# A change to a kernel

A Trainium2 kernel in raw Bass. Each change is traced through the code before it is run; then its result is given, and at the end why.

## The inputs

From the reference program:

~~~python
kernel_name = 'mk_gnn_preln_d4_gnn_r64_845fe5'
~~~

The reference program's inputs, by name, type and shape:

~~~text
x: float32 [100000, 32]
src: int32 [25000]
dst: int32 [25000]
edge_attr_32: float32 [25000, 32]
edge_attr_4: float32 [25000, 4]
edge_type_8: int32 [25000]
L0_gnn_W_l_in: float32 [64, 32]
L0_gnn_b_l_in: float32 [64]
L0_gnn_W_r_in: float32 [64, 32]
L0_gnn_W_l_out: float32 [32, 64]
L0_gnn_b_l_out: float32 [32]
L0_gnn_W_r_out: float32 [32, 64]
L1_gnn_W1: float32 [32, 128]
L1_gnn_b1: float32 [128]
L1_gnn_W2: float32 [128, 128]
L1_gnn_b2: float32 [128]
L1_gnn_W3: float32 [128, 32]
L1_gnn_b3: float32 [32]
L2_gnn_lin0_w: float32 [32, 32]
L2_gnn_lin0_b: float32 [32]
L2_gnn_en1_w: float32 [128, 32]
L2_gnn_en1_b: float32 [128]
L2_gnn_en2_w: float32 [1024, 128]
L2_gnn_en2_b: float32 [1024]
L2_gnn_conv_bias: float32 [32]
L2_gnn_gru_wih: float32 [96, 32]
L2_gnn_gru_whh: float32 [96, 32]
L2_gnn_gru_bih: float32 [96]
L2_gnn_gru_bhh: float32 [96]
L3_gnn_W1: float32 [8, 4, 32, 32]
L3_gnn_b1: float32 [8, 4, 32]
L3_gnn_W2: float32 [8, 4, 32, 32]
L3_gnn_b2: float32 [8, 4, 32]
~~~

## The kernel

This version passes the check below. Parts that the changes do not touch are left out, as marked.

~~~python
from contextlib import ExitStack
import numpy as np
import concourse.bass as bass
from concourse import mybir
P = 128
W = 512
Q = W // P
T = 4
D = 32
H0 = 64
H1 = 128
R = 8
# ... lines 13 to 22 left out
SPACES = (0, 1)
S_, D_ = SPACES
MATS = ["ident", "center", "next_quarter", "prev_quarter"] + [f"spread{t}" for t in range(T)] + ["member_mean"]
WEIGHTS = (["l0_l0", "l0_l1", "l0_r0", "l0_r1", "l0_ol0", "l0_ol1", "l0_or0", "l0_or1"]
           + [f"w1_{t}" for t in range(T)] + ["w2"] + [f"w3_{t}" for t in range(T)]
           + ["lin0", "ir", "iz", "in", "hr", "hz", "hn", "en2b", "rel_b0", "rel_b1"])
BIASES = ["b_in", "b_out", "b1", "b2", "b3", "lin0_b", "en1_b", "conv_b", "ir", "iz", "in", "hr", "hz", "hn",
          "zero", "eps", "one", "two", "r", "z", "nr", "nz", "nn"]
NB_LOADED = BIASES.index("r")
SIGNALS = ("head xb ln_c ln_relu ln_sq ln_v ln_s ln_sd ln_r0 ln_a ln_b ln_y ln_r ln_t ln agg l0a l0b l0ra l0rb l0x l0y g c1a c1b c5r lin hn hs m gr gz ghn "
           "gin r z rh npre n u1 u2 mt hrm pr rd mf scan q_head q1 q1r qd q2 q3 q4 q5 q6 q7 "
           "b1 b1r bd bk bm b3 b3t b4 tab_end carry tab_sum tab_t tab_rm zz zt ztc rg rgm oh ob obt obc th "
           "of ot oc l0x_mm deg_sd deg_r ends_row ends_sd ends_r ends_bc ends_t ends_d scattered ehp eh wep weo").split()
SHARED = dict(
    b1="q1", b1r="q1r", bd="qd", bk="q2", bm="q3", b3="q4", b3t="q5", b4="q6",
    ends_row="q1", ends_sd="q1r", ends_r="qd", ends_bc="q2", ends_t="q3", ends_d="q4", deg_sd="q5", deg_r="q6",
    ehp="q1", eh="q1r", wep="q5", weo="q6",
    m="q_head", gin="qd", npre="q2", u1="q3", u2="q4",
    agg="q1", l0a="q2", l0b="qd", l0ra="q_head", l0rb="g", l0x="hs", l0x_mm="c1a", l0y="q3",
    c1b="q5", scattered="q1", zz="q5", zt="q6", ztc="q7", rg="q1", rgm="q1r", pr="q6", oh="c5r", ob="c1a", obt="hs", obc="g", th="lin",
# ... lines 43 to 48 stand in the diff
    m = {"ident": np.eye(P), "center": np.eye(P) - np.kron(np.eye(T), np.full((D, D), 1.0 / D))}
    m["member_mean"] = np.zeros((P, P))
    m["member_mean"][:, 0:T] = np.kron(np.eye(T), np.full((D, 1), 1.0 / D))
    m["next_quarter"] = np.eye(P, k=D)
    m["prev_quarter"] = np.eye(P, k=-D)
    for t in range(T):
        s = np.zeros((P, P))
        s[t * D, :] = 1.0
        m[f"spread{t}"] = s
    return np.stack([m[k] for k in MATS], 1).astype(np.float32)
class Pass:
    def __init__(self, before, uses):
        self.base, self.uses = dict(before), {}
        for (kind, u), use in uses.items():
            self.use(before, kind, u, *use)
    def use(self, before, kind, u, per, blocks):
        key = (SHARED.get(kind, kind), u)
        assert key not in self.uses, (kind, u)
        self.base[key], self.uses[key] = before.get(key, 0), (per, blocks)
        before[key] = self.base[key] + per * blocks
    def n(self, kind, u, i, sub=0):
        key = (SHARED.get(kind, kind), u)
        return i * self.uses[key][0] + (self.base[key] + sub)
    def last(self, kind, u):
        key = (SHARED.get(kind, kind), u)
        per, blocks = self.uses[key]
        return self.base[key] + per * blocks - 1
def halves(n):
    return ((n + 1) // 2, n // 2)
# ... lines 78 to 81 left out
def plan(EB, NP):
    before = {}
    out = {}
    def add(name, both="", s="", d="", times={}, blocks=(EB, EB), wide=False, gather=True, alternate=""):
        uses = {}
        for u, more in ((S_, s), (D_, d)):
            for k in (both + " " + more).split():
                uses[k, u] = (times.get(k, 1), blocks[u])
        for k in alternate.split():
            for par in (0, 1):
                uses[k, par] = (2, EB) if wide else (1, halves(EB)[par])
        out[name] = Pass(before, uses)
# ... lines 94 to 100 stand in the diff
                out[name].use(before, k, par, per, halves(EB)[par])
# ... lines 102 to 112 stand in the diff
    add("P0", "head xb st_x" + LN, s="scan")
    add("WE", "ehp eh wep weo", s="ld_ea", times={"ehp": 2, "eh": 2, "wep": 2 * Q, "weo": 2 * Q})
    add_tab("T0")
    add("P1", "head st_x ld_x agg l0a l0b l0ra l0rb l0x l0x_mm", s="l0y scan", alternate="ld_gs ld_gd")
    add_tab("T1")
    add("P2", "head xb st_x ld_x ld_d g" + LN, s="scan", alternate="ld_gs ld_gd")
    add_tab("T2")
    add("P3", "head ld_d c1a g", alternate="ld_gs ld_gd")
    n4 = tuple(T * h for h in halves(EB))
# ... lines 122 to 145 left out
def gnn_kernel(nc, ins, out):
    GE = ins["edge_attr_T"].shape[1]
    EC = GE // T
    EB = EC // W
# ... lines 150 to 156 left out
    def dram(name, shape, dt=F32):
        return nc.dram_tensor(name, shape, dt, kind="Internal").ap()
    table = dram("table", (1 + EC, P))
    table4 = dram("table4", (1 + EC, T, P))
    last_of = dram("last_of", (NODES, 2))
# ... lines 162 to 168 stand in the diff
        one = lambda name: ctx.enter_context(nc.semaphore(name))
        def sems(names, n=2):
            return {k: [ctx.enter_context(nc.semaphore(f"{k}{u}")) for u in range(n)] for k in names}
        sig = {k: [None, None] for k in SIGNALS}
        for k in SIGNALS:
            for u in (0, 1):
                if k not in SHARED and (k, u) in used:
# ... lines 176 to 182 stand in the diff
        s_const, s_idx, s_bd, s_start, s_slot, s_settled = one("s_const"), one("s_idx"), one("s_blockdiag"), one("s_start"), one("s_slot"), one("s_settled")
        s_set, s_pset, s_aset = one("s_set_dve"), one("s_set_pe"), one("s_set_act")
        s_table, s_nodes, s_scat, s_own, s_end4 = one("s_table"), one("s_nodes"), one("s_scat"), one("s_own"), one("s_end4")
# ... lines 186 to 188 left out
        first = sb("first", [P, EC], BF16)
        scan = sb("scan", [P, EC + 1])
        h = [sb(f"h{u}", [P, EC]) for u in SPACES]
        G = [[sb(f"gathered{k}{u}", [P, W])[:] for u in SPACES] for k in (0, 1)]
        w = [[sb(f"w{k}{u}", [P, W]) for u in SPACES] for k in range(5)]
        xb = [sb(f"x_block{u}", [P, W]) for u in SPACES]
        db = [sb(f"d_block{u}", [P, W]) for u in SPACES]
        blocks4 = sb("blocks4", [P, T, W])
        hb = [blocks4[:, u, :] for u in SPACES]
        hn = [blocks4[:, 2 + u, :] for u in SPACES]
# ... lines 199 to 205 stand in the diff
        Z = [ring[2][:, k * W:k * W + W] for k in (0, 1)]
        ZT = [ring[3][:, k * W:k * W + W] for k in (0, 1)]
        mats = sb("mats", [P, len(MATS), P])
        wts = sb("wts", [P, len(WEIGHTS), P])
        bias = sb("bias", [P, len(BIASES)])
# ... lines 211 to 230 left out
        ps = ctx.enter_context(nc.psum_tensor("ps", [P, 8, W], F32))
        pA, pB, pC, pD = ([ps[:, 4 * u + k, :] for u in SPACES] for k in range(4))
# ... lines 233 to 247 left out
            def n(self, q, kind, i, sub=0):
                return q.n(kind, self.u, i, 2 * sub + self.turn)
# ... lines 250 to 255 left out
            def n(self, q, kind, i, sub=0):
                return q.n(kind, self.u, i, sub)
        chains = [Chain(c) for c in range(CHAINS)]
        space = [Space(u) for u in SPACES]
        one_col = lambda name: bias[:, BIASES.index(name):BIASES.index(name) + 1]
        mat = {k: mats[:, i, :] for i, k in enumerate(MATS)}
        wt = {k: wts[:, i, :] for i, k in enumerate(WEIGHTS)}
        def settle(eng):
            eng.sem_inc(s_settled, 1)
        def ready(eng, kind, u, n):
            eng.wait_ge(sig[kind][u], n + 1 + CREDIT)
            if eng is nc.sync or eng is nc.gpsimd:
                settle(eng)
        def spent(eng, kind, u, n, depth=1):
            eng.wait_ge(sig[kind][u], n + 1 - depth + CREDIT)
            if eng is nc.sync or eng is nc.gpsimd:
                settle(eng)
        def landed(eng, kind, u, n):
            eng.wait_ge(dma[kind][u], 16 * (n + 1) if isinstance(n, int) else (n + 1) * 16)
            if eng is nc.sync or eng is nc.gpsimd:
                settle(eng)
        def stored(eng, kind, u, n):
            eng.wait_ge(dma[kind][u], 16 * (n + 1) if isinstance(n, int) else (n + 1) * 16)
            if eng is nc.sync or eng is nc.gpsimd:
                settle(eng)
        def sweep(eng, blocks, body):
            if blocks >= 2:
                with eng.Fori(0, blocks // 2) as j:
                    for par in (0, 1):
# ... lines 285 to 290 stand in the diff
            start()
            sweep(eng, EB - 1, lambda i, par, j: body(i, par, j, *ahead(par, j)))
            last(EB - 1, (EB - 1) % 2, (EB - 1) // 2)
        def col(i):
            return bass.ts(i, W)
        def blk(t, i):
            return t[:, bass.ts(i, W)]
# ... lines 298 to 300 left out
        def pass_over(eng, name):
            for u in SPACES:
                if end_of[name][u]:
                    ready(eng, end_of[name][u], u, p_[name].last(end_of[name][u], u))
        block = ctx.enter_context(nc.Block())
        @block.sync
        def _(sp):
            for kind in SIGNALS:
                for u in (0, 1):
                    if kind not in SHARED and sig[kind][u]:
                        sp.sem_inc(sig[kind][u], CREDIT)
            at = 0
            for kind in STORES:
                for x in dma[kind]:
                    sp.dma_start(prime[at:at + 1, :], ins["mats"][at:at + 1, 0, :]).then_inc(x, 16)
                    at += 1
            for t in range(T):
                part = slice(t * D, t * D + D)
                sp.dma_start(h[0][part, :].bitcast(I32), ins["dst_fm"][t:t + 1, :].to_broadcast([D, EC])).then_inc(s_bd, 16)
                sp.dma_start(h[1][part, :].bitcast(I32), ins["dst_before_fm"][t:t + 1, :].to_broadcast([D, EC])).then_inc(s_bd, 16)
            for dst, name in ((mats, "mats"), (bias[:, 0:NB_LOADED], "biases"), (wts, "weights"), (en1, "en1"), (en2, "en2"),
# ... lines 322 to 326 left out
            sp.wait_ge(s_set, 1)
            sp.dma_start(last_of.rearrange("(p n) two -> p (n two)", p=P), scan[:, 0:NODES * 2 // P]).then_inc(s_start, 16)
            sp.dma_start(table[0:1, :], scan[0:1, 0:P]).then_inc(s_start, 16)
# ... lines 330 to 342 stand in the diff
                spent(sp, "head", D_, q.n("head", D_, i), 2)
                sp.dma_start(G[par][D_].rearrange("p (q f) -> p q f", q=Q),
                             table[bass.ds(i * W + 1, W), :].rearrange("(q p) f -> p q f", p=P)
                             ).then_inc(dma["ld_gd"][par], 16)
            def gru_io(name):
                def tiles(i, par, j):
                    edge_matrices(p_[name], i)
                def body(i, par, j, par1, j1):
                    d_rows(name, i + 1, par1, j1)
                    tiles(i, par, j)
                sweep_ahead(sp, lambda: d_rows(name, 0, 0, 0), body, tiles)
            def edge_matrices(q, i):
                for k in range(TILES):
                    spent(sp, "rd", S_, q.n("rd", S_, i, k), RING)
                    sp.dma_start(ring[k % RING][:], net[bass.ds(i * TILES + k, 1), :, :].rearrange("a p f -> p (a f)")
                                 ).then_inc(dma["ld_w"][k % RING], 16)
            def pass_io(name, x_load=(), x_store=(), x_kind="xb", d_load=(), rows=True, tiles=False):
                q = p_[name]
                def body(i, par, j):
                    if rows:
                        d_rows(name, i, par, j)
                    for u in x_load:
# ... lines 365 to 367 left out
                        sp.dma_start(xb[u][:], x_sp[u, :, col(i)]).then_inc(dma["ld_x"][u], 16)
                    for u in d_load:
                        spent(sp, end_of[name][u], u, q.n(end_of[name][u], u, i))
                        sp.dma_start(db[u][:], d_sp[u, :, col(i)]).then_inc(dma["ld_d"][u], 16)
                    for u in x_store:
                        ready(sp, x_kind, u, q.n(x_kind, u, i))
                        sp.dma_start(x_sp[u, :, col(i)], xb[u][:]).then_inc(dma["st_x"][u], 16)
# ... lines 375 to 380 left out
            def body(i, par, j):
                ready(sp, "deg_r", par, q.n("deg_r", par, j))
                sp.dma_start(d_sp[D_, :, col(i)], w[1][par][:]).then_inc(dma["st_d"][par], 16)
            sweep(sp, EB, body)
            q2 = p_["ENDS"]
            def body(i, par, j):
                ready(sp, "ends_d", par, q2.n("ends_d", par, j))
                sp.dma_start(d_sp[S_, :, col(i)], w[1][par][:]).then_inc(dma["st_d"][par], 16)
# ... lines 389 to 392 left out
            def body(i, par, j, q=q, q2=q2):
                for u in (0, 1):
                    spent(sp, "ehp", u, q2.n("ehp", u, i, 0))
                sp.dma_start(attr_in, ins["edge_attr_T"].rearrange("d (t e) -> d t e", t=T)[:, :, col(i)]
                             ).then_inc(dma["ld_ea"][0], 16)
                for u in SPACES:
                    ready(sp, "xb", u, q.n("xb", u, i))
                    sp.dma_start(x_sp[u, :, col(i)], xb[u][:]).then_inc(dma["st_x"][u], 16)
                for t in range(T):
                    for k in range(Q):
                        b, k2 = k % 2, k // 2
                        ready(sp, "weo", b, q2.n("weo", b, i, 2 * t + k2))
                        sp.dma_start(net[bass.ds(i * TILES + (k * T + t), 1), :, :].rearrange("a p f -> p (a f)"),
                                     ring[2 * b + k2]).then_inc(dma["st_we"][2 * b + k2], 16)
            sweep(sp, EB, body)
            for u in SPACES:
                stored(sp, "st_x", u, q.last("st_x", u) + 1)
            for k in range(RING):
                stored(sp, "st_we", k, EB * TILES // RING)
# ... lines 412 to 414 left out
            pass_io("P2", x_load=SPACES, x_store=SPACES, d_load=SPACES)
            tables("T2")
            pass_io("P3", d_load=SPACES)
# ... lines 418 to 430 stand in the diff
            q = p_["P4"]
            def body(i, par, j):
                for u in SPACES:
                    spent(sp, "g", u, q.n("g", u, i))
                    sp.dma_start(db[u][:], d_sp[u, :, col(i)]).then_inc(dma["ld_d"][u], 16)
                for t in range(T):
                    spent(sp, "q_head", D_, q.n("q_head", D_, i, t), 2)
                    sp.dma_start(G[t % 2][D_].rearrange("p (q f) -> p q f", q=Q),
                                 table4[bass.ds(i * W + 1, W), t, :].rearrange("(q p) f -> p q f", p=P)
                                 ).then_inc(dma["ld_gd"][t % 2], 16)
# ... lines 441 to 453 left out
            with sp.Fori(0, NP) as i:
                for c, b in enumerate(chains):
                    spent(sp, "head", b.u, b.n(q, "head", i), 2)
                    sp.dma_start(b.g.rearrange("p (q f) -> p q f", q=Q),
                                 ins["x"][bass.ds((i * CHAINS + c) * W, W), :].rearrange("(p q) f -> p q f", q=Q)
                                 ).then_inc(dma["ld_n"][c], 16)
                for c, b in enumerate(chains):
                    ready(sp, "oc", b.u, b.n(q, "oc", i))
                    sp.dma_start(out[bass.ds((i * CHAINS + c) * W, W), :].rearrange("(p q) f -> p q f", q=Q),
                                 b.out.rearrange("p (q f) -> p q f", q=Q)).then_inc(dma["st_out"][c], 16)
# ... lines 464 to 468 left out
        def _(pool):
# ... lines 470 to 495 left out
            def body(i, par, j):
                spent(pool, "ends_row", par, q2.n("ends_row", par, j))
                spent(pool, "ends_sd", par, q2.n("ends_sd", par, j))
                fetch(i, idx["src"], slot[par], last_of, lambda k: pair_slot[par][:, k, :], s_tg[par], slots[0], 1, 0)
# ... lines 500 to 503 left out
            q3 = p_["P0"]
            x_rows = ins["x"].rearrange("r (t f) -> (r t) f", t=T)
            def body(i, par, j):
                for u, name in ((S_, "src"), (D_, "dst")):
                    spent(pool, "head", u, q3.n("head", u, i), 2)
                    fetch(i, idx[name], (slot if u == S_ else slot_d)[par], x_rows,
                          lambda k: G[par][u][:, k * D:k * D + D], dma["ld_g0"][2 * u + par], slots[0], 2, u)
# ... lines 511 to 515 left out
                def body(i, par, j):
                    spent(pool, "head", S_, q.n("head", S_, i), 2)
                    fetch(i, idx["row"], slot[par], table.rearrange("r (t f) -> (r t) f", t=T),
                          lambda k: G[par][S_][:, k * D:k * D + D], dma["ld_gs"][par], slots[0], 1, 0)
# ... lines 520 to 523 left out
            q4 = p_["P4"]
# ... lines 525 to 541 left out
            q5 = p_["P13"]
# ... lines 543 to 558 left out
        def _(pe):
            mm = nc.tensor.matmul
            def turn(dst, src):
                for k in range(Q):
                    last = nc.tensor.transpose(dst[:, k * P:k * P + P], src[:, k * P:k * P + P], mat["ident"])
                return last
# ... lines 565 to 567 left out
            def variances(q, b, i, sub=0):
                ready(pe, "ln_sq", b.u, b.n(q, "ln_sq", i, sub))
                for k in range(Q):
                    last = mm(b.small[:, k * T:k * T + T], b.w[0][:, k * P:k * P + P], member_mean, start=True, stop=True)
# ... lines 572 to 599 left out
            def edge_messages(q, i):
# ... lines 601 to 603 left out
                for k in range(Q):
                    last = mm(pC[S_][:, k * P:k * P + P], msg_rows[:, k * P:k * P + P], mat["ident"],
                              start=False, stop=(k == Q - 1))
                last.then_inc(sig["mf"][S_], 1)
            def relation_messages(q, i, kind, layer):
# ... lines 609 to 611 left out
                for g in range(Q + 1):
# ... lines 613 to 618 left out
                    if g:
                        ready(pe, "ztc", S_, q.n("ztc", S_, i, g - 1))
                        for half, bank in enumerate((pD, pA)):
                            spent(pe, "rgm", S_, q.n("rgm", S_, i, 2 * (g - 1) + half), 2)
                            for t in (0, 1):
                                at = (2 * half + t) * P
                                last = mm(bank[S_][:, t * D * R:(t + 1) * D * R], ZT[(g - 1) % 2][:, at:at + P],
# ... lines 626 to 630 left out
                for k in range(Q):
                    last = mm(pA[S_][:, k * P:k * P + P], msg_rows[:, k * P:k * P + P], mat["ident"],
# ... lines 633 to 639 left out
                def body(i, par, j):
                    ready(pe, "tab_sum", par, q.n("tab_sum", par, j))
                    spent(pe, "tab_rm", par, q.n("tab_rm", par, j))
                    turn(pD[par], tab_in[par]).then_inc(sig["tab_t"][par], 1)
# ... lines 644 to 655 left out
            def body(i, par, j):
                ready(pe, "ends_bc", par, q.n("ends_bc", par, j))
                spent(pe, "ends_d", par, q.n("ends_d", par, j))
                turn(pA[par], w[0][par]).then_inc(sig["ends_t"][par], 1)
# ... lines 660 to 663 left out
            def body(i, par, j, q=q, q2=p_["WE"]):
# ... lines 665 to 674 left out
                def hidden(t):
                    mm(pA[t % 2], en1[:], attr_in[:, t, :], start=True, stop=True).then_inc(sig["ehp"][t % 2], 1)
                hidden(0)
                for t in range(T):
# ... lines 679 to 681 left out
                    for k in range(Q):
# ... lines 683 to 686 left out
                        mm(pC[b], lhs, en2[:, W:2 * W], start=True, stop=True).then_inc(sig["wep"][b], 1)
# ... lines 688 to 690 left out
            def sage(q, u, i, state, messages):
                for k, (dst, kind) in enumerate(((pB, "l0a"), (pC, "l0b"))):
                    mm(dst[u], wt[f"l0_l{k}"], w[0][u][:], start=True, stop=False)
                    mm(dst[u], wt[f"l0_r{k}"], state, start=False, stop=True).then_inc(sig[kind][u], 1)
                ready(pe, "l0ra", u, q.n("l0ra", u, i))
                ready(pe, "l0rb", u, q.n("l0rb", u, i))
                if messages:
                    mm(pA[u], wt["l0_ol0"], w[1][u][:], start=True, stop=False)
                    mm(pA[u], wt["l0_ol1"], w[2][u][:], start=False, stop=True).then_inc(sig["l0y"][u], 1)
                mm(pD[u], wt["l0_or0"], w[1][u][:], start=True, stop=False)
                mm(pD[u], wt["l0_or1"], w[2][u][:], start=False, stop=True).then_inc(sig["l0x_mm"][u], 1)
            def body(i, par, j, q=q):
                for u in SPACES:
                    head(q, u, i, par, j, ("ld_gs", "ld_gd")[u], end_of["P1"][u])
                for u in SPACES:
                    ready(pe, "agg", u, q.n("agg", u, i))
                    sage(q, u, i, blk(h[u], i), u == S_)
# ... lines 708 to 710 left out
            def body(i, par, j, q=q):
                for u in SPACES:
                    head(q, u, i, par, j, ("ld_gs", "ld_gd")[u], end_of["P2"][u])
                layer_norm(q, space, i)
# ... lines 715 to 717 left out
            def body(i, par, j, q=q):
                for u in SPACES:
                    head(q, u, i, par, j, ("ld_gs", "ld_gd")[u], end_of["P3"][u])
            sweep(pe, EB, body)
# ... lines 722 to 728 stand in the diff
                    mm(pB[par], mat[f"spread{t}"], db[par][:], start=True, stop=True
# ... lines 730 to 764 stand in the diff
            def body(i, par, j, q=q):
                for u in SPACES:
                    head(q, u, i, par, j, ("ld_gs", "ld_gd")[u], end_of["P5"][u])
                layer_norm(q, space, i)
                for u in SPACES:
                    ready(pe, "ln", u, q.n("ln", u, i))
                    mm(pD[u], wt["lin0"], hb[u], start=True, stop=True).then_inc(sig["lin"][u], 1)
                edge_messages(q, i)
            sweep(pe, EB, body)
            tables("T5", "P5")
            for k, name in enumerate(GRU_PASSES):
# ... lines 776 to 784 left out
                def messages(i, par, j, q=q):
# ... lines 786 to 788 left out
                    for k in range(Q):
                        last = mm(pC[S_][:, k * P:k * P + P], sum_rows[par][:, k * P:k * P + P], mat["ident"],
                                  start=False, stop=(k == Q - 1))
                    last.then_inc(sig["mf"][S_], 1)
                def body(i, par, j, par1, j1):
                    step(i + 1, par1, j1)
                    messages(i, par, j)
# ... lines 796 to 798 left out
            def body(i, par, j, q=q):
                for u in SPACES:
                    head(q, u, i, par, j, ("ld_gs", "ld_gd")[u], end_of["P11"][u])
                    gru(q, u, i, blk(h[u], i))
                layer_norm(q, space[:1], i)
                relation_messages(q, i, "ln", 0)
# ... lines 805 to 807 left out
            def body(i, par, j, q=q):
                head(q, S_, i, par, j, "ld_gs", "scan")
                relation_messages(q, i, "th", 1)
# ... lines 811 to 815 left out
            with pe.Fori(0, NP) as i:
# ... lines 817 to 831 left out
                for t in range(T):
# ... lines 833 to 836 left out
                    for b in chains:
                        ready(pe, "q1r", b.u, b.n(q, "q1r", i, t))
                        mm(b.a, wt["w2"], b.w[1], start=True, stop=True).then_inc(sig["q5"][b.u], 1)
                    for b in chains:
                        ready(pe, "q6", b.u, b.n(q, "q6", i, t))
                        mm(b.b, wt[f"w3_{t}"], b.w[2], start=(t == 0), stop=(t == T - 1)).then_inc(sig["q7"][b.u], 1)
                layer_norm(q, chains, i, 2)
                for b in chains:
                    ready(pe, "ln", b.u, b.n(q, "ln", i, 2))
                    mm(b.a, wt["lin0"], b.h, start=True, stop=True).then_inc(sig["lin"][b.u], 1)
                for k in range(STEPS):
                    for b in chains:
                        ready(pe, "hn", b.u, b.n(q, "hn", i, k))
                        mm(b.a, wt["hr"], b.new, start=True, stop=True).then_inc(sig["gr"][b.u], 1)
                        mm(b.b, wt["hz"], b.new, start=True, stop=True).then_inc(sig["gz"][b.u], 1)
                    for b in chains:
                        ready(pe, "r", b.u, b.n(q, "r", i, k))
                        mm(b.a, wt["hn"], b.new, start=True, stop=True).then_inc(sig["ghn"][b.u], 1)
                for b in chains:
                    ready(pe, "of", b.u, b.n(q, "of", i))
                    turn(b.a, b.w[0]).then_inc(sig["ot"][b.u], 1)
            q = p_["P13"]
            def body(i, par, j, q=q):
                head(q, D_, i, par, j, "ld_gd", "oc")
                ready(pe, "of", D_, q.n("of", D_, i))
                turn(pB[D_], w[0][D_]).then_inc(sig["ot"][D_], 1)
            sweep(pe, EB, body)
        @block.scalar
        def _(act):
            f = nc.scalar.activation
            def layer_norm(q, bs, i, sub=0):
                for b in bs:
                    ready(act, "ln_c", b.u, b.n(q, "ln_c", i, sub))
                    f(b.w[0], b.centred, ACT.Square).then_inc(sig["ln_sq"][b.u], 1)
                    f(b.w[1], b.centred, ACT.Relu).then_inc(sig["ln_relu"][b.u], 1)
                for b in bs:
                    ready(act, "ln_s", b.u, b.n(q, "ln_s", i, sub))
# ... lines 874 to 884 stand in the diff
                    f(dst[u][:], src[u], ACT.Relu, bias=one_col("b_in")).then_inc(sig[out_kind][u], 1)
            def gru(q, u, i):
                ready(act, "gr", u, q.n("gr", u, i))
                f(w[1][u][:], pB[u], ACT.Sigmoid, bias=one_col("r")).then_inc(sig["r"][u], 1)
                ready(act, "gz", u, q.n("gz", u, i))
                f(w[2][u][:], pC[u], ACT.Sigmoid, bias=one_col("z")).then_inc(sig["z"][u], 1)
            def gru_new(q, u, i):
                ready(act, "npre", u, q.n("npre", u, i))
                f(w[1][u][:], w[4][u][:], ACT.Tanh, bias=one_col("in")).then_inc(sig["n"][u], 1)
            def rows(q, i):
                ready(act, "mt", S_, q.n("mt", S_, i))
                f(h_rows[:], pB[S_], ACT.Copy).then_inc(sig["hrm"][S_], 1)
            def relation(q, i):
                rows(q, i)
                ready(act, "obt", S_, q.n("obt", S_, i))
                f(w[1][S_][:], pC[S_], ACT.Copy).then_inc(sig["obc"][S_], 1)
                for g in range(Q):
                    ready(act, "zt", S_, q.n("zt", S_, i, g))
                    spent(act, "rg", S_, q.n("rg", S_, i, 2 * g), 3)
                    f(ZT[g % 2], (pB, pC)[g % 2][S_], ACT.Copy).then_inc(sig["ztc"][S_], 1)
            act.wait_ge(s_const, 16 * 10)
            q = p_["T_setup"]
            def body(i, par, j, q=q):
                ready(act, "tab_sum", par, q.n("tab_sum", par, j))
                spent(act, "deg_r", par, q.n("deg_r", par, j))
                f(w[0][par][:], tab_in[par][:], ACT.Sqrt, bias=one_col("two")).then_inc(sig["deg_sd"][par], 1)
                ready(act, "tab_t", par, q.n("tab_t", par, j))
                f(ends[:, bass.ds(i * TILES, TILES), 1:2],
                  pD[par].rearrange("p (k f) -> p k f", f=D)[:, :, 0:1], ACT.Identity, bias=one_col("one")
                  ).then_inc(sig["tab_rm"][par], 1)
            sweep(act, EB, body)
            q = p_["ENDS"]
            def body(i, par, j, q=q):
                act.wait_ge(s_tg[par], (j + 1) * (16 * TILES))
                spent(act, "ends_bc", par, q.n("ends_bc", par, j))
                f(deg_small[par][:].rearrange("p (k a) -> p k a", a=1), pair_slot[par][:, :, 1:2], ACT.Sqrt, bias=one_col("one")
                  ).then_inc(sig["ends_sd"][par], 1)
                ready(act, "ends_t", par, q.n("ends_t", par, j))
                stored(act, "st_d", par, q.n("st_d", par, j))
                f(w[1][par][:], pA[par], ACT.Copy).then_inc(sig["ends_d"][par], 1)
# ... lines 925 to 928 left out
            def body(i, par, j, q=q, q2=p_["WE"]):
                for u in SPACES:
                    ready(act, "head", u, q.n("head", u, i))
                    stored(act, "st_x", u, q.n("st_x", u, i))
                    f(xb[u][:], pA[u], ACT.Copy).then_inc(sig["xb"][u], 1)
                layer_norm(q, space, i)
                def hidden(t):
                    ready(act, "ehp", t % 2, q2.n("ehp", t % 2, i, t // 2))
                    f(w[0][t % 2][:], pA[t % 2], ACT.Relu, bias=one_col("en1_b")).then_inc(sig["eh"][t % 2], 1)
                hidden(0)
                for t in range(T):
                    if t + 1 < T:
                        hidden(t + 1)
                    for k in (0, 2):
                        ready(act, "wep", 0, q2.n("wep", 0, i, 2 * t + k // 2))
                        stored(act, "st_we", k // 2, i * T + t)
                        f(ring[k // 2], ps[:, 1:3, :].rearrange("p a f -> p (a f)"), ACT.Copy).then_inc(sig["weo"][0], 1)
# ... lines 946 to 948 left out
            def body(i, par, j, q=q):
                for u in SPACES:
                    ready(act, "head", u, q.n("head", u, i))
                    f(w[0][u][:], pA[u], ACT.Copy).then_inc(sig["agg"][u], 1)
                for u in SPACES:
                    sage(q, u, i)
# ... lines 955 to 957 left out
            def body(i, par, j, q=q):
                layer_norm(q, space, i)
            sweep(act, EB, body)
# ... lines 961 to 984 stand in the diff
            def body(i, par, j, q=q):
                for u in SPACES:
                    ready(act, "c1b", u, q.n("c1b", u, i))
                    f(w[2][u][:], w[1][u][:], ACT.Relu, bias=one_col("b3")).then_inc(sig["c5r"][u], 1)
                layer_norm(q, space, i)
                for u in SPACES:
                    ready(act, "lin", u, q.n("lin", u, i))
                    f(hn[u], pD[u], ACT.Relu, bias=one_col("lin0_b")).then_inc(sig["hn"][u], 1)
                rows(q, i)
            sweep(act, EB, body)
            tables("T5")
            def gru_pass(q, more):
                def body(i, par, j):
                    for u in SPACES:
                        ready(act, "head", u, q.n("head", u, i))
                        f(w[0][u][:], pA[u], ACT.Relu, bias=one_col("conv_b")).then_inc(sig["m"][u], 1)
                        gru(q, u, i)
                    for u in SPACES:
                        gru_new(q, u, i)
                    more(i, par, j)
                sweep(act, EB, body)
            for k, name in enumerate(GRU_PASSES):
                def new_rows(i, par, j, q=p_[name]):
                    ready(act, "mt", S_, q.n("mt", S_, i))
                    spent(act, "pr", S_, q.n("pr", S_, i), TILES + 1)
                    f(state_rows[par][:], pB[S_], ACT.Copy).then_inc(sig["hrm"][S_], 1)
# ... lines 1011 to 1018 left out
            def body(i, par, j, q=q):
                ready(act, "head", S_, q.n("head", S_, i))
                f(hb[S_], pA[S_], ACT.Tanh).then_inc(sig["th"][S_], 1)
                relation(q, i)
# ... lines 1023 to 1066 left out
            def body(i, par, j, q=q):
                ready(act, "ot", D_, q.n("ot", D_, i))
                spent(act, "scattered", D_, q.n("scattered", D_, i))
                f(db[D_][:], pB[D_], ACT.Copy).then_inc(sig["oc"][D_], 1)
            sweep(act, EB, body)
        @block.vector
        def _(dve):
# ... lines 1074 to 1232 left out
            for t in range(T):
                last = v.tensor_copy(spread_bf[:, t, :], mat[f"spread{t}"])
# ... lines 1235 to 1269 left out
            def body(i, par, j, q=q):
                for u in SPACES:
                    landed(dve, "ld_x", u, q.n("ld_x", u, i))
                    sage(q, u, i, 0, "l0x")
                ready(dve, "l0y", S_, q.n("l0y", S_, i))
                run_sums(q, i, pA[S_])
# ... lines 1276 to 1278 left out
            def body(i, par, j, q=q):
# ... lines 1280 to 1284 left out
                for u in SPACES:
                    ready(dve, "ln", u, q.n("ln", u, i))
                    landed(dve, "ld_d", u, q.n("ld_d", u, i))
                    v.tensor_tensor(blk(h[u], i), hb[u], db[u][:], ALU.mult).then_inc(sig["g"][u], 1)
# ... lines 1289 to 1293 left out
            def body(i, par, j, q=q):
                for u in SPACES:
                    ready(dve, "head", u, q.n("head", u, i))
                    v.tensor_tensor(w[0][u][:], blk(h[u], i), pA[u], ALU.add).then_inc(sig["c1a"][u], 1)
                for u in SPACES:
                    ready(dve, "c1a", u, q.n("c1a", u, i))
                    landed(dve, "ld_d", u, q.n("ld_d", u, i))
                    v.tensor_tensor(blk(h[u], i), w[0][u][:], db[u][:], ALU.mult).then_inc(sig["g"][u], 1)
# ... lines 1302 to 1304 left out
            for t in range(T):
                def body(i, par, j, t=t, q=q):
                    off = t * halves(EB)[par]
                    ready(dve, "b1r", par, q.n("b1r", par, j, off))
                    ready(dve, "bd", par, q.n("bd", par, j, off))
                    v.tensor_tensor(w[2][par][:], w[1][par][:], pB[par], ALU.mult).then_inc(sig["bm"][par], 1)
# ... lines 1311 to 1313 left out
                    v.tensor_tensor_scan(w[3][par][:], pC[par], w[2][par][:], carry[:], ALU.mult, ALU.add
                                         ).then_inc(sig["b3"][par], 1)
                    ready(dve, "b3", par, q.n("b3", par, j, off))
# ... lines 1317 to 1319 left out
            def body(i, par, j, q=q):
                for t in range(T):
                    for u in SPACES:
# ... lines 1323 to 1333 stand in the diff
                    ready(dve, "q7", u, q.n("q7", u, i, T - 1))
                    v.tensor_tensor(blk(h[u], i), pD[u], db[u][:], ALU.mult).then_inc(sig["g"][u], 1)
                ready(dve, "g", S_, q.n("g", S_, i))
                run_sums(q, i, blk(h[S_], i))
# ... lines 1338 to 1340 left out
            def body(i, par, j, q=q):
                for u in SPACES:
                    ready(dve, "head", u, q.n("head", u, i))
                    v.tensor_tensor(w[0][u][:], blk(h[u], i), pA[u], ALU.add).then_inc(sig["c1a"][u], 1)
                for u in SPACES:
                    ready(dve, "c1a", u, q.n("c1a", u, i))
                    landed(dve, "ld_d", u, q.n("ld_d", u, i))
                    v.tensor_tensor(w[1][u][:], w[0][u][:], db[u][:], ALU.mult).then_inc(sig["c1b"][u], 1)
# ... lines 1349 to 1353 left out
                for u in SPACES:
                    ready(dve, "hn", u, q.n("hn", u, i))
                    settle(dve)
                    v.tensor_copy(blk(h[u], i), hn[u]).then_inc(sig["hs"][u], 1)
# ... lines 1358 to 1360 left out
            for k, name in enumerate(GRU_PASSES):
                q = p_[name]
                def own_state(q, i):
                    ready(dve, "hn", S_, q.n("hn", S_, i))
                    settle(dve)
                    v.tensor_copy(blk(h[S_], i), hn[S_]).then_inc(sig["hs"][S_], 1)
# ... lines 1367 to 1375 left out
                def body(i, par, j, par1, j1, q=q):
                    edge_tiles(q, i, state_rows[par], sum_rows[par], stages(q, i + 1))
                def last(i, par, j, q=q):
                    edge_tiles(q, i, state_rows[par], sum_rows[par], {})
# ... lines 1380 to 1396 left out
            def body(i, par, j, q=q):
                relation_messages(q, i)
# ... lines 1399 to 1429 left out
            def body(i, par, j, q=q):
                ready(dve, "head", D_, q.n("head", D_, i))
                landed(dve, "ld_x", D_, q.n("ld_x", D_, i))
                v.tensor_tensor(w[0][D_][:], xb[D_][:], pA[D_], ALU.add).then_inc(sig["of"][D_], 1)
            sweep(dve, EB, body)
def kernel(**inputs):
# ... lines 1436 to 1443 left out
    EB = -(-edges // (W * T))
    NR, EC = NP * CHAINS * W, EB * W
# ... lines 1446 to 1454 left out
    before = _np.concatenate([_np.full((1,), -1, dst.dtype), dst[:-1]])
    after = _np.concatenate([dst[1:], _np.full((1,), -1, dst.dtype)])
    def quarters(v):
        return _np.ascontiguousarray(v.reshape(T, EC))
    def four(m, rows, cols, r_step=None, c_step=None, ts=range(T)):
# ... lines 1460 to 1516 left out
~~~

## The check

Each version is built for the chip and then run in the instruction-level simulator with its race detector on. The run must end, and the outputs must be finite and agree with the reference within bounds. A version can fail by a data race, a semaphore race, a deadlock, NaN or inf, wrong values, a read of memory that it has not written, or a refusal by the build. The simulator fills memory that was never written with NaN and refuses most reads of bytes that still belong to an earlier tile.

## Change 1, to the kernel above

~~~diff
--- before.py
+++ after.py
@@ -43,6 +43,7 @@
     tab_sum="q1", tab_t="q1r", tab_rm="q7", tab_end="c1a", carry="lin")
 LOADS = "ld_gs ld_gd ld_g4 ld_x ld_d ld_w ld_ea ld_n".split()
 STORES = "st_x st_tab st_tab4 st_we st_out st_d".split()
+ROWS = 4
 CHAINS = 4
 RING = 4
 def shape_matrices():
@@ -94,7 +95,7 @@
     K16 = {"pr": TILES, "rd": TILES}
     KR = {"zz": Q, "zt": Q, "ztc": Q, "rg": 2 * Q, "rgm": 2 * Q, "rd": 2 * Q}
     Q4 = {k: T for k in "q_head q1 q1r qd q2 q3 q4 q5 q6 q7".split()}
-    tab = "tab_sum tab_t tab_rm st_tab"
+    tab = "tab_sum tab_t tab_rm"
     def alternate_only(name, kinds, per=1):
         for k in kinds.split():
             for par in (0, 1):
@@ -102,11 +103,14 @@
     def add_tab(name):
         add(name, s="tab_end carry", blocks=(1, 1))
         alternate_only(name, tab)
+        for b in range(ROWS):
+            out[name].use(before, "st_tab", b, 1, len(range(b, EB, ROWS)))
     def ring(p):
         for slot in range(RING):
             p.use(before, "ld_w", slot, TILES // RING, EB)
     add_tab("T_setup")
-    before["st_tab", 0] = before["st_tab", 1] = 0
+    for b in range(ROWS):
+        before["st_tab", b] = 0
     alternate_only("T_setup", "deg_sd deg_r st_d")
     add("ENDS")
     alternate_only("ENDS", "ends_row ends_sd ends_r ends_bc ends_t ends_d st_d")
@@ -162,7 +166,7 @@
     x_sp = dram("x_sp", (2, P, EC))
     d_sp = dram("d_sp", (2, P, EC))
     net = dram("net", (SLOT_TILES, P, D * D))
-    prime = dram("prime", (16, P))
+    prime = dram("prime", (32, P))
     with ExitStack() as ctx:
         def sb(name, shape, dt=F32):
             return ctx.enter_context(nc.sbuf_tensor(name, shape, dt))
@@ -176,7 +180,8 @@
                     sig[k][u] = one(f"{k}{u}")
         for k, other in SHARED.items():
             sig[k] = sig[other]
-        dma = sems([k for k in LOADS + STORES if k not in ("ld_w", "st_we", "ld_n", "st_out")])
+        dma = sems([k for k in LOADS + STORES if k not in ("ld_w", "st_we", "ld_n", "st_out", "st_tab")])
+        dma.update(sems(["st_tab"], ROWS))
         dma["ld_g0"] = sems(["ld_g0"], 4)["ld_g0"]
         dma.update(sems(["ld_w", "st_we"], RING))
         dma.update(sems(["ld_n", "st_out"], CHAINS))
@@ -199,7 +204,7 @@
         attr_in = blocks4[0:D, :, :]
         h_rows, msg_rows = w[3][0], w[4][0]
         state_rows, sum_rows = xb, db
-        tab_in, tab_out = w[3], w[4]
+        tab_in, tab_out = w[3], [w[4][0], w[4][1], w[2][0], w[2][1]]
         ring_all = sb("ring", [P, RING * D * D])
         ring = [ring_all[:, k * D * D:(k + 1) * D * D] for k in range(RING)]
         picked = [ring[k][:, 0:W] for k in (0, 1)]
@@ -285,6 +290,14 @@
                         body(j * 2 + par, par, j)
             if blocks % 2:
                 body(blocks - 1, 0, blocks // 2)
+        def sweep_rows(eng, body):
+            n = ROWS
+            if EB >= n:
+                with eng.Fori(0, EB // n) as trip:
+                    for k in range(n):
+                        body(trip * n + k, k % 2, trip * (n // 2) + k // 2, k, trip)
+            for i in range(EB // n * n, EB):
+                body(i, i % 2, i // 2, i % n, i // n)
         def ahead(par, j):
             return 1 - par, j + par
         def sweep_ahead(eng, start, body, last):
@@ -330,13 +343,13 @@
             sp.dma_start(table4[0:1].rearrange("a t f -> a (t f)"), scan[0:1, 0:T * P]).then_inc(s_start, 16)
             def tables(name):
                 q = p_[name]
-                def body(i, par, j):
+                def body(i, par, j, buffer, trip):
                     ready(sp, "tab_rm", par, q.n("tab_rm", par, j))
                     sp.dma_start(table[bass.ds(i * W + 1, W), :].rearrange("(q p) f -> p q f", p=P),
-                                 tab_out[par][:].rearrange("p (q f) -> p q f", q=Q)).then_inc(dma["st_tab"][par], 16)
-                sweep(sp, EB, body)
-                for par in (0, 1):
-                    stored(sp, "st_tab", par, q.last("st_tab", par) + 1)
+                                 tab_out[buffer][:].rearrange("p (q f) -> p q f", q=Q)).then_inc(dma["st_tab"][buffer], 16)
+                sweep_rows(sp, body)
+                for b in range(ROWS):
+                    stored(sp, "st_tab", b, q.last("st_tab", b) + 1)
                 sp.sem_inc(s_table, 1)
             def d_rows(name, i, par, j):
                 q = p_[name]
@@ -418,13 +431,17 @@
             pass_over(sp, "P3")
             q = p_["T3"]
             for t in range(T):
-                def body(i, par, j, t=t):
+                def load(i, par, j, t=t):
                     spent(sp, "bd", par, q.n("bd", par, j, t * halves(EB)[par]))
                     sp.dma_start(db[par][:], d_sp[S_, :, col(i)]).then_inc(dma["ld_d"][par], 16)
+                def store(i, par, j, t=t):
                     ready(sp, "b4", par, q.n("b4", par, j, t * halves(EB)[par]))
                     sp.dma_start(table4[bass.ds(i * W + 1, W), t, :].rearrange("(q p) f -> p q f", p=P),
                                  w[4][par][:].rearrange("p (q f) -> p q f", q=Q)).then_inc(dma["st_tab4"][par], 16)
-                sweep(sp, EB, body)
+                def body(i, par, j, par1, j1):
+                    load(i + 1, par1, j1)
+                    store(i, par, j)
+                sweep_ahead(sp, lambda: load(0, 0, 0), body, store)
             for par in (0, 1):
                 stored(sp, "st_tab4", par, q.last("st_tab4", par) + 1)
             sp.sem_inc(s_table, 1)
@@ -722,7 +739,7 @@
             pass_over(pe, "P3")
             q = p_["T3"]
             for t in range(T):
-                def body(i, par, j, t=t, q=q):
+                def products(i, par, j, t=t, q=q):
                     spent(pe, "b4", par, q.n("b4", par, j, t * halves(EB)[par]))
                     mm(pA[par], wt[f"w1_{t}"], blk(h[S_], i), start=True, stop=True).then_inc(sig["b1"][par], 1)
                     landed(pe, "ld_d", par, q.n("ld_d", par, j, t * halves(EB)[par]))
@@ -730,35 +747,53 @@
                        ).then_inc(sig["bd"][par], 1)
                     mm(pC[par], spread_bf[:, t, :], blk(keep, i), start=True, stop=True
                        ).then_inc(sig["bk"][par], 1)
+                def sums(i, par, j, t=t, q=q):
                     ready(pe, "b3", par, q.n("b3", par, j, t * halves(EB)[par]))
                     turn(pD[par], w[3][par]).then_inc(sig["b3t"][par], 1)
-                sweep(pe, EB, body)
+                def body(i, par, j, par1, j1):
+                    products(i + 1, par1, j1)
+                    sums(i, par, j)
+                sweep_ahead(pe, lambda: products(0, 0, 0), body, sums)
             for par in (0, 1):
                 ready(pe, "b4", par, q.last("b4", par))
             q = p_["P4"]
             def body(i, par, j, q=q):
-                for t in range(T):
-                    for u in SPACES:
-                        if u == S_:
-                            pe.wait_ge(dma["ld_g4"][t % 2], (i * 2 + (t // 2 + 1)) * (16 * Q))
-                        else:
-                            landed(pe, "ld_gd", t % 2, q.n("ld_gd", t % 2, i, t // 2))
-                        spent(pe, "q3", u, q.n("q3", u, i, t))
-                        turn(pA[u], G[t % 2][u]).then_inc(sig["q_head"][u], 1)
-                        spent(pe, "q6", u, q.n("q6", u, i, t))
-                        mm(pB[u], wt[f"w1_{t}"], blk(h[u], i), start=True, stop=True).then_inc(sig["q1"][u], 1)
-                        spent(pe, "q4", u, q.n("q4", u, i, t))
-                        landed(pe, "ld_d", u, q.n("ld_d", u, i))
-                        mm(pC[u], mat[f"spread{t}"], db[u][:], start=True, stop=True).then_inc(sig["qd"][u], 1)
-                    for u in SPACES:
-                        ready(pe, "q4", u, q.n("q4", u, i, t))
-                        mm(pB[u], wt["w2"], w[2][u][:], start=True, stop=True).then_inc(sig["q5"][u], 1)
-                    for u in SPACES:
-                        ready(pe, "q6", u, q.n("q6", u, i, t))
-                        if t == 0:
-                            spent(pe, "g", u, q.n("g", u, i))
-                        mm(pD[u], wt[f"w3_{t}"], w[3][u][:], start=(t == 0), stop=(t == T - 1)
-                           ).then_inc(sig["q7"][u], 1)
+                def rows(u, t):
+                    if u == S_:
+                        pe.wait_ge(dma["ld_g4"][t % 2], (i * 2 + (t // 2 + 1)) * (16 * Q))
+                    else:
+                        landed(pe, "ld_gd", t % 2, q.n("ld_gd", t % 2, i, t // 2))
+                    spent(pe, "q3", u, q.n("q3", u, i, t))
+                    turn(pA[u], G[t % 2][u]).then_inc(sig["q_head"][u], 1)
+                    spent(pe, "q6", u, q.n("q6", u, i, t))
+                    mm(pB[u], wt[f"w1_{t}"], blk(h[u], i), start=True, stop=True).then_inc(sig["q1"][u], 1)
+                def degrees(u, t):
+                    spent(pe, "q4", u, q.n("q4", u, i, t))
+                    landed(pe, "ld_d", u, q.n("ld_d", u, i))
+                    mm(pC[u], mat[f"spread{t}"], db[u][:], start=True, stop=True).then_inc(sig["qd"][u], 1)
+                def second(u, t):
+                    ready(pe, "q4", u, q.n("q4", u, i, t))
+                    mm(pB[u], wt["w2"], w[2][u][:], start=True, stop=True).then_inc(sig["q5"][u], 1)
+                def third(u, t):
+                    ready(pe, "q6", u, q.n("q6", u, i, t))
+                    if t == 0:
+                        spent(pe, "g", u, q.n("g", u, i))
+                    mm(pD[u], wt[f"w3_{t}"], w[3][u][:], start=(t == 0), stop=(t == T - 1)
+                       ).then_inc(sig["q7"][u], 1)
+                for t in range(T + 1):
+                    if t < T:
+                        rows(S_, t)
+                    if t:
+                        second(D_, t - 1)
+                    if t < T:
+                        degrees(S_, t)
+                    if t:
+                        third(D_, t - 1)
+                    if t < T:
+                        rows(D_, t)
+                        second(S_, t)
+                        degrees(D_, t)
+                        third(S_, t)
             sweep(pe, EB, body)
             tables("T4", "P4")
             q = p_["P5"]
@@ -874,11 +909,11 @@
                     f(b.root, b.var, ACT.Sqrt).then_inc(sig["ln_sd"][b.u], 1)
             def tables(name):
                 q = p_[name]
-                def body(i, par, j):
+                def body(i, par, j, buffer, trip):
                     ready(act, "tab_t", par, q.n("tab_t", par, j))
-                    stored(act, "st_tab", par, q.n("st_tab", par, j))
-                    f(tab_out[par][:], pD[par], ACT.Copy).then_inc(sig["tab_rm"][par], 1)
-                sweep(act, EB, body)
+                    stored(act, "st_tab", buffer, q.n("st_tab", buffer, trip))
+                    f(tab_out[buffer][:], pD[par], ACT.Copy).then_inc(sig["tab_rm"][par], 1)
+                sweep_rows(act, body)
             def sage(q, u, i):
                 for k, (src, dst, kind, out_kind) in enumerate(((pB, w[1], "l0a", "l0ra"), (pC, w[2], "l0b", "l0rb"))):
                     ready(act, kind, u, q.n(kind, u, i))
@@ -961,24 +996,35 @@
             tables("T2")
             q = p_["T3"]
             for t in range(T):
-                def body(i, par, j, t=t, q=q):
+                def hidden(i, par, j, t=t, q=q):
+                    ready(act, "b1", par, q.n("b1", par, j, t * halves(EB)[par]))
+                    f(w[1][par][:], pA[par], ACT.Relu, bias=one_col("b1")).then_inc(sig["b1r"][par], 1)
+                def sums(i, par, j, t=t, q=q):
                     off = t * halves(EB)[par]
-                    ready(act, "b1", par, q.n("b1", par, j, off))
-                    f(w[1][par][:], pA[par], ACT.Relu, bias=one_col("b1")).then_inc(sig["b1r"][par], 1)
                     ready(act, "b3t", par, q.n("b3t", par, j, off))
                     stored(act, "st_tab4", par, q.n("st_tab4", par, j, off))
                     f(w[4][par][:], pD[par], ACT.Copy).then_inc(sig["b4"][par], 1)
-                sweep(act, EB, body)
+                def body(i, par, j, par1, j1):
+                    hidden(i + 1, par1, j1)
+                    sums(i, par, j)
+                sweep_ahead(act, lambda: hidden(0, 0, 0), body, sums)
             q = p_["P4"]
             def body(i, par, j, q=q):
-                for t in range(T):
-                    for u in SPACES:
-                        ready(act, "q1", u, q.n("q1", u, i, t))
-                        f(w[1][u][:], pB[u], ACT.Relu, bias=one_col("b1")).then_inc(sig["q1r"][u], 1)
-                    for u in SPACES:
-                        ready(act, "q5", u, q.n("q5", u, i, t))
-                        spent(act, "q7", u, q.n("q7", u, i, t))
-                        f(w[3][u][:], pB[u], ACT.Relu, bias=one_col("b2")).then_inc(sig["q6"][u], 1)
+                def first(u, t):
+                    ready(act, "q1", u, q.n("q1", u, i, t))
+                    f(w[1][u][:], pB[u], ACT.Relu, bias=one_col("b1")).then_inc(sig["q1r"][u], 1)
+                def second(u, t):
+                    ready(act, "q5", u, q.n("q5", u, i, t))
+                    spent(act, "q7", u, q.n("q7", u, i, t))
+                    f(w[3][u][:], pB[u], ACT.Relu, bias=one_col("b2")).then_inc(sig["q6"][u], 1)
+                for t in range(T + 1):
+                    if t < T:
+                        first(S_, t)
+                    if t:
+                        second(D_, t - 1)
+                    if t < T:
+                        first(D_, t)
+                        second(S_, t)
             sweep(act, EB, body)
             tables("T4")
             q = p_["P5"]
@@ -1323,11 +1369,9 @@
                         ready(dve, "q1r", u, q.n("q1r", u, i, t))
                         ready(dve, "qd", u, q.n("qd", u, i, t))
                         v.tensor_tensor(w[2][u][:], w[1][u][:], pC[u], ALU.mult).then_inc(sig["q2"][u], 1)
-                    for u in SPACES:
                         ready(dve, "q2", u, q.n("q2", u, i, t))
                         ready(dve, "q_head", u, q.n("q_head", u, i, t))
                         v.tensor_tensor(w[4][u][:], w[2][u][:], pA[u], ALU.add).then_inc(sig["q3"][u], 1)
-                    for u in SPACES:
                         ready(dve, "q3", u, q.n("q3", u, i, t))
                         v.tensor_tensor(w[2][u][:], w[4][u][:], pC[u], ALU.mult).then_inc(sig["q4"][u], 1)
                 for u in SPACES:
~~~

### Trace

1. The diff in order.
   - `ROWS = 4` is new. `st_tab` leaves the two-way `tab` kinds. `add_tab` registers it for b = 0..3 with `len(range(b, EB, ROWS))` uses, and the `before` reset covers four keys.
   - `prime` has 32 rows, and `dma["st_tab"]` has four semaphores.
   - `tab_out` becomes w[4][0], w[4][1], w[2][0], w[2][1].
   - `sweep_rows` is new. SP and ACT `tables` use it with `buffer` and `trip`.
   - T3 on SP, PE and ACT is split in two and runs through `sweep_ahead`. It writes db, w[1], w[4] and banks pA..pD of each parity.
   - P4 on PE, ACT and DVE is reordered per space: w[1..4][u], pA..pD[u], q_head..q7.

2. Priming. STORES semaphores are now st_x 2, st_tab 4, st_tab4 2, st_we 4, st_out 4, st_d 2, which is 18 rows. The old total of 16 filled `prime` exactly; 32 rows hold 18. The source `ins["mats"][at:at+1, 0, :]` has 128 rows. The names st_tab0..3 do not collide with st_tab40 and st_tab41.

3. `sweep_rows` indices. Trip 0 gives (i, par, j, buffer) = (0,0,0,0), (1,1,0,1), (2,0,1,2), (3,1,1,3). Trip 1 starts (4,0,2,0). With EB = 6 the tail gives i=4: par 0, j 2, buffer 0, trip 1; i=5: par 1, j 2, buffer 1, trip 1. These par and j equal those of PE's two-way sweep, so `tab_t` and `tab_rm` counts agree for odd EB too.

4. `st_tab` counts. After priming, the value is 16. In T0 base is 0: ACT at trip 0 waits 16·(0+0+1)=16, and at trip 1 waits 32, which is prime plus store 0. The end wait is `q.last + 1`: with EB = 6, buffer 0 has two uses, last=1, so it waits 16·3=48 = prime + 2 stores. Buffer 3 has one use and waits 32. A buffer with no use (EB < 4) has last=-1 and waits 16, already met. Could two DMAs be in flight on one semaphore? Store trip k follows `tab_rm`, which follows ACT's wait for store k-1, so no.

5. w[2] as a store source: are earlier readers done? Before T1, PE reads w[2][u] in `sage`; before T4, PE reads it in the w2 matmul and DVE reads it for q3. ACT first writes w[2][0] at i=2, after `ready(act, "tab_t", par, ...)`. That increment is on a PE transpose behind all matmuls of the pass, and matmuls complete in program order as the Trainium skill's TensorE page says. PE had itself waited on `tab_sum` from DVE, behind DVE's reads. Closed on the visible lines.

6. Is w[2] overwritten while a store still reads it? SP waits all four `stored(sp, "st_tab", b, ...)` before `s_table`, and later `d_rows` follow on SP's own queue. P1's next writer of w[2][u], ACT `sage`, needs `l0b`, which follows `head`, which follows `ld_gs`/`ld_gd`. The D side is ordered by SP's queue; the S side by Pool's wait on the table, whose line is left out. The old w[4] buffers had the same need. GRU's z write needs gr, then m, then head. The node pass loads x on SP; its relation to the last tables is in omitted lines. Whether DVE's `tables` uses w[2] as scratch is also omitted (lines 1074-1232), so nothing can be claimed there.

7. T3, SP. Order: load(0), load(1), store(0), load(2), store(1). load(2) waits bd of block 0 through `spent(sp, "bd", par, ...)`, so db[0] has been read and PE's wait on the first `ld_d[0]` has passed. load(i+1) precedes the wait for b4(i). For the next t, load(0) takes offset halves(EB)[0], waiting for the last even block of the old t, whose products were issued. No cycle appears.

8. T3, PE. Order: products(0), products(1), sums(0), products(2), sums(1). products(2) overwrites pA, pB, pC[0] after `spent(pe, "b4", 0, ...)`, meaning b4(0) is done. b4(0) is an ACT instruction after hidden(0) and after b3t(0), hence after DVE's b3(0) and bm(0). All readers of those banks are finished. sums(0) was issued before that wait, so it can be met. products(1) writes banks 4..6 while DVE and ACT use 0..3: no shared bank.

9. T3, ACT and DVE. hidden(1) precedes sums(0) and needs only b1(1), issued before sums(0) on PE. hidden(2) overwrites w[1][0], which bm(0) read; b1(2) comes after b4(0), so it is ordered. DVE writes w[2][0] and w[3][0] for block 2 after b1r(2), hence after b3t(0) completed its read of w[3][0]. `carry` stays in DVE's unchanged order. At a t boundary with odd EB, sums(EB-1) comes before hidden(0), and PE's products(0) waits that same b4. Closures such as `products` are called inside their own t iteration, with `t=t` bound.

10. P4 order on PE for a middle t: rows(S,t), second(D,t-1), degrees(S,t), third(D,t-1), rows(D,t), second(S,t), degrees(D,t), third(S,t). ACT: first(S,t), second(D,t-1), first(D,t), second(S,t). DVE: S q2,q3,q4, then D q2,q3,q4. Is there a cycle?
    - rows(S,t) needs q3 and q6 of (S,t-1), both reached in the previous iteration.
    - second(D,t-1) needs q4(D,t-1); its q1r and qd come from rows(D,t-1) and degrees(D,t-1), issued before.
    - third(D,t-1) needs ACT second(D,t-1), behind first(S,t), which needs q1(S,t) from rows(S,t), issued first.
    - second(S,t) needs q4(S,t), whose qd came from degrees(S,t), already issued; DVE's D part of t-1 needs nothing later.
    - third(S,t) needs ACT second(S,t), behind first(D,t), whose q1(D,t) came from rows(D,t), issued before.
    At t=0 the `if t` parts vanish; at t=4 only second(D,3) and third(D,3) remain. No wait points forward.

11. P4 hazards. pA[u] is overwritten after q3; pC[u] after q4; pB[u] by rows after q6. pB[u] by second comes after q4(t), behind q2(t), behind q1r(t). ACT first(u,t) overwrites w[1][u] after q1(u,t), which PE issued after waiting q3(u,t-1), past the q2 read. DVE q2(u,t) overwrites w[2][u] only after q1r(u,t), behind PE's wait on q6(u,t-1), hence after q5(u,t-1) read it. w[3][u] is guarded by `spent(act, "q7", ...)`. Adjacent DVE steps retain their q2 and q3 waits, so no same-engine read is left bare.

12. P4 accumulation and block edge. pD[S] and pD[D] are banks 3 and 7, so the interleaved start flags do not clear each other. third(D,0) waits g(D) of the previous block, which needs q7(D,3) from third(D,3), issued at t=4. The multiply writes blk(h[u], i) after q7(3), past rows(u,3). For block i+1, rows(S,0) finds its gather two q_heads behind. `ld_gd` and `ld_g4` waits go in t order in each space, as before.

13. Semaphores grow by two and SBUF does not grow. ACT copies PSUM to SBUF fp32 w[2], the same kind of operand as w[4]. Every visible count and ordering closes. The riskiest new access is ACT's write to w[2] in `tables`, closed by `tab_t` before and the four `stored` waits after; only unseen scratch use leaves doubt. The forecast is a pass.

Verdict before the run: it passes the check (chance of passing: 87 in 100).

### Result

The version passed the check.

## Why change 1 passed

A near version failed with a semaphore race:

~~~text
SemaphoreRace: Activation (I-13824) waits for semaphore $201 st_tab0 >= 48, which can be met by SP (I-735) (incremented it to 48) and also by SP (I-765) (incremented it to 64): on hardware the wait may pass after either.
~~~

From that version to this one (the hunks that bear on the fault; 2 others are left out):

~~~diff
--- before.py
+++ after.py
@@ -103,9 +104,12 @@
         add(name, s="tab_end carry", blocks=(1, 1))
         alternate_only(name, tab)
+        for b in range(ROWS):
+            out[name].use(before, "st_tab", b, 1, len(range(b, EB, ROWS)))
     def ring(p):
         for slot in range(RING):
             p.use(before, "ld_w", slot, TILES // RING, EB)
     add_tab("T_setup")
-    before["st_tab", 0] = before["st_tab", 1] = 1
+    for b in range(ROWS):
+        before["st_tab", b] = 0
     alternate_only("T_setup", "deg_sd deg_r st_d")
     add("ENDS")
@@ -177,5 +181,6 @@
         for k, other in SHARED.items():
             sig[k] = sig[other]
-        dma = sems([k for k in LOADS + STORES if k not in ("ld_w", "st_we", "ld_n", "st_out")])
+        dma = sems([k for k in LOADS + STORES if k not in ("ld_w", "st_we", "ld_n", "st_out", "st_tab")])
+        dma.update(sems(["st_tab"], ROWS))
         dma["ld_g0"] = sems(["ld_g0"], 4)["ld_g0"]
         dma.update(sems(["ld_w", "st_we"], RING))
@@ -287,11 +292,11 @@
                 body(blocks - 1, 0, blocks // 2)
         def sweep_rows(eng, body):
-            n = len(tab_out)
+            n = ROWS
             if EB >= n:
                 with eng.Fori(0, EB // n) as trip:
                     for k in range(n):
-                        body(trip * n + k, k % 2, trip * (n // 2) + k // 2, k)
+                        body(trip * n + k, k % 2, trip * (n // 2) + k // 2, k, trip)
             for i in range(EB // n * n, EB):
-                body(i, i % 2, i // 2, i % n)
+                body(i, i % 2, i // 2, i % n, i // n)
         def ahead(par, j):
             return 1 - par, j + par
@@ -320,5 +325,5 @@
             at = 0
             for kind in STORES:
-                for x in dma[kind] * (2 if kind == "st_tab" else 1):
+                for x in dma[kind]:
                     sp.dma_start(prime[at:at + 1, :], ins["mats"][at:at + 1, 0, :]).then_inc(x, 16)
                     at += 1
@@ -339,11 +344,11 @@
             def tables(name):
                 q = p_[name]
-                def body(i, par, j, buffer):
+                def body(i, par, j, buffer, trip):
                     ready(sp, "tab_rm", par, q.n("tab_rm", par, j))
                     sp.dma_start(table[bass.ds(i * W + 1, W), :].rearrange("(q p) f -> p q f", p=P),
-                                 tab_out[buffer][:].rearrange("p (q f) -> p q f", q=Q)).then_inc(dma["st_tab"][par], 16)
+                                 tab_out[buffer][:].rearrange("p (q f) -> p q f", q=Q)).then_inc(dma["st_tab"][buffer], 16)
                 sweep_rows(sp, body)
-                for par in (0, 1):
-                    stored(sp, "st_tab", par, q.last("st_tab", par) + 1)
+                for b in range(ROWS):
+                    stored(sp, "st_tab", b, q.last("st_tab", b) + 1)
                 sp.sem_inc(s_table, 1)
             def d_rows(name, i, par, j):
@@ -905,7 +910,7 @@
             def tables(name):
                 q = p_[name]
-                def body(i, par, j, buffer):
+                def body(i, par, j, buffer, trip):
                     ready(act, "tab_t", par, q.n("tab_t", par, j))
-                    stored(act, "st_tab", par, q.n("st_tab", par, j, -1))
+                    stored(act, "st_tab", buffer, q.n("st_tab", buffer, trip))
                     f(tab_out[buffer][:], pD[par], ACT.Copy).then_inc(sig["tab_rm"][par], 1)
                 sweep_rows(act, body)
~~~

The change holds four row buffers in flight during `tables`, so the risk is a buffer rewritten before its store has landed. The deciding line is `.then_inc(dma["st_tab"][buffer], 16)`, paired with `stored(act, "st_tab", buffer, q.n("st_tab", buffer, trip))`.

The near version kept one semaphore per parity, primed twice, and incremented `dma["st_tab"][par]`. Its base was 1 and ACT waited with `q.n("st_tab", par, j, -1)`, so in T0 at j = 2 (block 4) it waited for 16·3 = 48. Priming gives 32, the store of block 0 makes 48, and the store of block 2 makes 64. Both stores could be in flight, and the message names exactly those two values on `st_tab0`; likely I-735 is block 0's store and I-765 block 2's.

The rule that fits the message, for DMA increments on one semaphore: an increment that a wait does not count must be ordered after the wait or after the increments that the wait counts; block 2's store was ordered after neither. The Trainium skill's DMA page gives the chip side: two DMAs in flight on one semaphore can fill its count early, so each in-flight slot needs its own.

Here buffer 0's second store comes only after `tab_rm`, which ACT raises after waiting for 32, prime plus the first store. One store per semaphore is in flight. The chip behaviour was not run.

The trace in hindsight. The forecast was right. Step 4 decided it: "Could two DMAs be in flight on one semaphore?" closes through `tab_rm` and ACT's own wait. Its numbers recount: 16 after priming, 32 at trip 1, and end waits of 48 for a buffer with two uses and 32 for one. Step 2's 18 prime rows also recount, against 16 before. The reuse of w[2] in steps 5 and 6 rested partly on omitted lines: Pool's wait on the table and DVE's `tables`. The pass settles that doubt, and the one about the P4 and T3 reorderings, for the simulator only.

To carry over. When a kernel gains more DMA buffers than completion semaphores, check for each wait that every increment of that semaphore which it does not count is ordered after the wait or after the increments that it counts; keeping at most one DMA per semaphore in flight is one way. Recount base, priming and last-use waits per buffer rather than per parity.
